# Adjacency stream repacked so that neighbouring units arrive in one double-width DMA, with ring placement, arrival counts and the load loop rewritten to match

A Trainium2 kernel in raw Bass, reviewed for correctness before it was run.

## The reference

~~~python
import numpy as np
import jax
import jax.numpy as jnp
def _softmax(x, axis=-1):
    return jax.nn.softmax(x, axis=axis)
def _gelu(x):
    return jax.nn.gelu(x, approximate=True)
def _silu(x):
    return jax.nn.silu(x)
def _sigmoid(x):
    return jax.nn.sigmoid(x)
def _layernorm(x, axis=-1, eps=1e-05):
    m = jnp.mean(x, axis=axis, keepdims=True)
    v = jnp.var(x, axis=axis, keepdims=True)
    return (x - m) / jnp.sqrt(v + eps)
def _scatter_add(tgt, idx, src, axis=0):
    return tgt.at[idx].add(src)
def _segment_sum(src, seg, n):
    return jax.ops.segment_sum(src, seg, n)
kernel_name = 'mk_adj_preln_d4_adj_r2_ef943c'
def setup_inputs(seed: int=0):
    np.random.seed(seed)
    _w = jnp.asarray
    def _rec_inputs():
        import jax
        import jax.numpy as jnp
        _gk = jax.random.key(seed)
        x = -0.000929 + 1 * jax.random.normal(jax.random.fold_in(_gk, 1), (8192, 64), jnp.float32)
        _a = jax.random.bernoulli(jax.random.fold_in(_gk, 2), 0.000488281, (8192, 8192))
        _a = jnp.logical_or(_a, jnp.eye(8192, dtype=bool))
        _af = _a.astype(jnp.float32)
        _af = _af * jax.random.uniform(jax.random.fold_in(_gk, 3), (8192, 8192), jnp.float32, 0.05, 1)
        adj = _af
        return (x, adj)
    x, adj = _rec_inputs()
    def _L0_gnn_setup():
        import jax, jax.numpy as jnp
        import numpy as np
        P_DROP = 0.1
        key = jax.random.key(seed)
        k1, k2, k3 = jax.random.split(key, 3)
        N, D = (8192, 64)
        x = jax.random.normal(k1, (N, D), dtype=jnp.float32)
        adj = jax.random.uniform(k2, (N, N), dtype=jnp.float32)
        u = jax.random.uniform(k3, (N, D), dtype=jnp.float32)
        return {'x': x, 'adj': adj, 'u': u}
    _L0_gnn_all = _L0_gnn_setup()
    _L0_gnn_in = {k: v for k, v in _L0_gnn_all.items() if k in ('u',)}
    del _L0_gnn_all
    def _L1_gnn_setup():
        import jax, jax.numpy as jnp
        import numpy as np
        N, D_IN, D_OUT = (8192, 64, 64)
        AVG_DEG = 32.0
        L2_EPS = 1e-12
        key = jax.random.key(seed)
        kx, ka, kw, kb = jax.random.split(key, 4)
        X = jax.random.normal(kx, (N, D_IN), dtype=jnp.float32)
        adj = (jax.random.uniform(ka, (N, N)) < AVG_DEG / N).astype(jnp.float32)
        bound = 1.0 / np.sqrt(2 * D_IN)
        W = jax.random.uniform(kw, (2 * D_IN, D_OUT), dtype=jnp.float32, minval=-bound, maxval=bound)
        b = jax.random.uniform(kb, (D_OUT,), dtype=jnp.float32, minval=-bound, maxval=bound)
        return {'X': X, 'adj': adj, 'W': W, 'b': b}
    _L1_gnn_all = _L1_gnn_setup()
    _L1_gnn_in = {k: v for k, v in _L1_gnn_all.items() if k in ('W', 'b')}
    del _L1_gnn_all
    def _L2_gnn_setup():
        import jax, jax.numpy as jnp
        import numpy as np
        N = 8192
        IN_C = 64
        OUT_C = 64
        key = jax.random.key(seed)
        k1, k2, k3 = jax.random.split(key, 3)
        g_data = jax.random.normal(k1, (N, IN_C), dtype=jnp.float32)
        g_adj = jax.random.uniform(k2, (N, N), dtype=jnp.float32)
        bound = 1.44 * np.sqrt(6.0 / (IN_C + OUT_C))
        W = jax.random.uniform(k3, (IN_C, OUT_C), dtype=jnp.float32, minval=-bound, maxval=bound)
        return {'g_data': g_data, 'g_adj': g_adj, 'W': W}
    _L2_gnn_all = _L2_gnn_setup()
    _L2_gnn_in = {k: v for k, v in _L2_gnn_all.items() if k in ('W',)}
    del _L2_gnn_all
    def _L3_gnn_setup():
        import jax, jax.numpy as jnp
        import numpy as np
        N = 8192
        F = 64
        O = 64
        key = jax.random.key(seed)
        k1, k2, k3 = jax.random.split(key, 3)
        features = jax.random.normal(k1, (N, F), dtype=jnp.float32)
        adj = jax.random.uniform(k2, (N, N), dtype=jnp.float32)
        W = jax.random.normal(k3, (O, 2 * F), dtype=jnp.float32)
        return {'features': features, 'adj': adj, 'W': W}
    _L3_gnn_all = _L3_gnn_setup()
    _L3_gnn_in = {k: v for k, v in _L3_gnn_all.items() if k in ('W',)}
    del _L3_gnn_all
    return {'x': x, 'adj': adj, 'L0_gnn_u': _L0_gnn_in['u'], 'L1_gnn_W': _L1_gnn_in['W'], 'L1_gnn_b': _L1_gnn_in['b'], 'L2_gnn_W': _L2_gnn_in['W'], 'L3_gnn_W': _L3_gnn_in['W']}
def reference(x, adj, L0_gnn_u, L1_gnn_W, L1_gnn_b, L2_gnn_W, L3_gnn_W):
    import jax
    import jax.numpy as jnp
    def _L0_gnn_ref(x, adj, u):
        import jax, jax.numpy as jnp
        import numpy as np
        P_DROP = 0.1
        keep = (u >= P_DROP).astype(x.dtype)
        x_drop = x * keep / (1.0 - P_DROP)
        return jnp.matmul(adj, x_drop)
    def _L1_gnn_ref(X, adj, W, b):
        import jax, jax.numpy as jnp
        import numpy as np
        N, D_IN, D_OUT = (8192, 64, 64)
        AVG_DEG = 32.0
        L2_EPS = 1e-12
        deg = jnp.clip(jnp.sum(adj, axis=1, keepdims=True) + 1.0, 1.0, None)
        h_neigh = (adj @ X + X) / deg
        concat = jnp.concatenate([X, h_neigh], axis=1)
        z = concat @ W + b
        out = jax.nn.relu(z)
        norm = jnp.linalg.norm(out, axis=1, keepdims=True)
        return out / jnp.maximum(norm, L2_EPS)
    def _L2_gnn_ref(g_data, g_adj, W):
        import jax, jax.numpy as jnp
        import numpy as np
        N = 8192
        IN_C = 64
        OUT_C = 64
        n = g_adj.shape[0]
        a = g_adj + jnp.eye(n, dtype=g_adj.dtype)
        deg = a.sum(axis=1)
        dinv = jnp.where(deg > 0, deg ** (-0.5), 0.0)
        a_norm = dinv[:, None] * a * dinv[None, :]
        out = a_norm @ g_data
        out = out @ W
        return out
    def _L3_gnn_ref(features, adj, W):
        import jax, jax.numpy as jnp
        import numpy as np
        N = 8192
        F = 64
        O = 64
        deg = jnp.sum(adj, axis=1, keepdims=True)
        neigh = adj @ features / (deg + 1.0)
        data = jnp.concatenate([features, neigh], axis=-1)
        return data @ W.T
    h = jnp.maximum(_layernorm(x, axis=-1), 0.0)
    x = x + _L0_gnn_ref(h, adj, L0_gnn_u)
    h = jnp.maximum(_layernorm(x, axis=-1), 0.0)
    x = x + _L1_gnn_ref(h, adj, L1_gnn_W, L1_gnn_b)
    h = jnp.maximum(_layernorm(x, axis=-1), 0.0)
    x = x + _L2_gnn_ref(h, adj, L2_gnn_W)
    h = jnp.maximum(_layernorm(x, axis=-1), 0.0)
    x = x + _L3_gnn_ref(h, adj, L3_gnn_W)
    return x
_drawn_inputs = setup_inputs
def setup_inputs(seed=0):
    import zlib
    import numpy as np
    out = dict(_drawn_inputs(seed))
    spreads = {}
    factors = {'L1_gnn_b': 4.111}
    for name, (base, spread) in spreads.items():
        noise = np.random.default_rng([zlib.crc32(name.encode()), seed]).standard_normal(out[name].shape)
        drawn = base * np.exp(spread * noise) if base else spread * noise
        out[name] = jnp.asarray(drawn.astype(out[name].dtype))
    for name, factor in factors.items():
        out[name] = (out[name] * factor).astype(out[name].dtype)
    return out
~~~

## The kernel before

This version passed the check below.

Parts that the change does not touch are left out, as marked.

~~~python
from contextlib import ExitStack
import concourse.bass as bass
from concourse import mybir
N = 8192
F = 64
P = 128
TILES = N // P
ROWS = 16
LAST = ROWS - 1
TPR = TILES // ROWS
COLS = TPR * P
FEATS = TPR * F
UNIT = TPR * COLS
RING = 12
QUARTERS = 4
HEAD = 4
LAYERS = 4
P_DROP = 0.1
LN_EPS = 1e-5
L2_EPS = 1e-12
LEAST_DEGREE = 2.0 ** -100
SINGLES = [list(range(LAST, b, -1)) for b in range(ROWS)]
PE_SUMS = [SINGLES[b][1:7 - b] for b in range(6)] + [[]] * (ROWS - 6)
DVE_SUMS = [[g for g in SINGLES[b] + list(range(b)) if g not in PE_SUMS[b]] for b in range(ROWS)]
FIRST_A = (((3, 1), (1, 1)), ((3, 2), (2, 1)), ((3, 3), (2, 2)))
FIRST_C = (((0, 0), (1, 0)), ((3, 0), (2, 0)))
SECOND_D = (((1, 0), (0, 0)), ((2, 0), (3, 0)), ((1, 1), (3, 1)), ((2, 1), (3, 2)), ((2, 2), (3, 3)))
# ... lines 28 to 31 left out
HEAD_PLACE = {2: upper, 3: lower}
GROUPS_AFTER = {b: [] for b in range(HEAD, ROWS)}
for quad in range(3):
    pending = list(range(4 * quad + 3))
    for b in range(4 * quad + 4, 4 * quad + 8):
        share = -(-len(pending) // (4 * quad + 8 - b))
        GROUPS_AFTER[b] = [(quad, r) for r in pending[:share]]
        pending = pending[share:]
FINAL_ROWS = [0, 1, 14, 13, 12] + list(range(2, 12))
GROUPS = [qr for b in range(HEAD, ROWS) for qr in GROUPS_AFTER[b]] + [(3, r) for r in FINAL_ROWS]
def group_sources(quad, r):
    return [g for g in range(4 * quad, 4 * quad + 4) if g > r]
ORDER = (list(range(ROWS)), list(range(LAST, -1, -1)), list(range(ROWS)),
         [0, 1, 15, 14, 13, 12] + list(range(2, 12)))
def rank(layer, b):
    return layer * ROWS + ORDER[layer].index(b)
PARTS = ([(1, b) for b in range(LAST)] + [(2, b) for b in range(LAST - 1, -1, -1)] +
         [(3, b) for b in range(LAST)])
TURNS_LATE = {4: [0], 5: [1, 2], 6: [3, 4]} | {b: [b - 2] for b in range(7, ROWS)}
TURNS = ([(1, b) for b in (14, 13, 12, 11, 15, 10, 9, 8, 7, 6, 5, 4, 3, 2, 1, 0)] +
        [(3, b) for b in range(ROWS)])
BANK_UP = {13: 0, 12: 2, 11: 4, 14: 3, 10: 1}
for b in range(9, -1, -1):
    BANK_UP[b] = BANK_UP[b + 5]
BANK_DOWN = {3: 0, 1: 3, 2: 2, 0: 4} | {b: (1, 0, 2)[(b - HEAD) % 3] for b in range(HEAD, ROWS)}
GROUP_BANKS = (3, 4)
def loads_in_order():
    out = []
    for b in range(ROWS):
        out += [(1, b, g) for g in SINGLES[b]] + [(1, b, g) for g in range(b - 1)] + [("diag", 1, b)]
        out += [(1, b, b - 1)] if b else []
    out += [(2, *upper(job)) for step in FIRST_A + FIRST_C for job in step]
    for b in range(LAST - 1 - HEAD, -1, -1):
        out += [(2, b, g) for g in range(LAST, b, -1)]
    out += [(3, *lower(job)) for step in FIRST_A + FIRST_C for job in step]
    for b in range(HEAD, ROWS):
        out += [(3, b, g) for g in range(b - 1)] + [("diag", 3, b), (3, b, b - 1)]
        out += [(4, r, g) for quad, r in GROUPS_AFTER[b] for g in group_sources(quad, r)]
    return out + [(4, r, g) for r in FINAL_ROWS for g in group_sources(3, r)]
LOADS = loads_in_order()
RING_LOADS = [key for key in LOADS if key[0] != "diag"]
PLACE = {key: n for n, key in enumerate(RING_LOADS)}
DIAGS = {key: n for n, key in enumerate(key for key in LOADS if key[0] == "diag")}
def units_let_go():
    out = list(RING_LOADS)
    for phase in (2, 3):
        at = PLACE[(phase, *HEAD_PLACE[phase](FIRST_A[0][0]))]
        ended = [(phase, *HEAD_PLACE[phase](job)) for step in SECOND_D for job in step]
        out[at:at + len(ended)] = ended
    return out
FREED = {key: n for n, key in enumerate(units_let_go())}
SUMMED = {key: n for n, key in enumerate((1, b, g) for b in range(ROWS) for g in DVE_SUMS[b])}
PROLOGUE = (3, 2, 1, 0)
ADDED = [1, 3, 2, 0] + list(range(HEAD, ROWS))
USED = [b for b in ADDED if b > 0]
def gnn_stack(nc, x_in, u_in, stream_in, w1_in, b1_in, w2_in, w3_in, x_out):
    fp32 = mybir.dt.float32
    ALU = mybir.AluOpType
    ACT = mybir.ActivationFunctionType
    X = mybir.AxisListType.X
    ctx = ExitStack()
    with ctx:
        def sbuf(name, shape):
            return ctx.enter_context(nc.sbuf_tensor(name, shape, fp32))
        def psum(name, shape):
            return ctx.enter_context(nc.psum_tensor(name, shape, fp32))
        def sem(name):
            return ctx.enter_context(nc.semaphore(name))
        x = sbuf("x", [P, TILES * F])
        h = [sbuf(f"h{i}", [P, TILES * F]) for i in range(2)]
        u = h[1]
        ring = [sbuf(f"ring{i}", [P, UNIT]) for i in range(RING)]
        diag = [sbuf(f"diag{i}", [P, UNIT]) for i in range(2)]
        y = sbuf("y", [P, ROWS * COLS])
        row_sum = sbuf("row_sum", [P, UNIT])
        row_total = [sbuf(f"row_total{i}", [P, 2 * COLS]) for i in range(2)]
        z_sb = sbuf("z_sb", [P, FEATS])
        centred = sbuf("centred", [P, FEATS])
        squares = sbuf("squares", [P, FEATS])
        scaled = [sbuf(f"scaled{i}", [P, FEATS]) for i in range(2)]
        ident = sbuf("ident", [P, P])
        picker = sbuf("picker", [P, 2 * F - 1])
        degree_rows = sbuf("degree_rows", [P, COLS])
        below = sbuf("below", [P, LAYERS, F])
        bias = sbuf("bias", [P, F])
        mean = sbuf("mean", [P, TILES // QUARTERS])
        to_root = sbuf("to_root", [P, TILES // QUARTERS])
        rooted = sbuf("rooted", [P, TILES // QUARTERS])
        inverse = sbuf("inverse", [P, TILES // QUARTERS])
        deg_to_root = sbuf("deg_to_root", [P, TILES])
        deg_rooted = sbuf("deg_rooted", [P, TILES])
        degree = sbuf("degree", [P, TILES])
        deg_clipped = sbuf("deg_clipped", [P, TILES])
        deg_clipped_inverse = sbuf("deg_clipped_inverse", [P, TILES])
        deg_inverse = sbuf("deg_inverse", [P, TILES])
        deg_rsqrt = sbuf("deg_rsqrt", [P, TILES])
        acc = [psum(f"acc{i}", [P, COLS]) for i in range(5)]
        Z = psum("Z", [P, FEATS])
        HT = psum("HT", [P, 2 * P])
        DEG = psum("DEG", [P, COLS])
        xu_loaded = [sem(f"xu_loaded{q}") for q in range(QUARTERS)]
        weights_loaded = sem("weights_loaded")
        consts_ready = sem("consts_ready")
        gp_step = sem("gp_step")
        unit_loaded = [sem(f"unit_loaded{i}") for i in range(RING)]
        diag_loaded = [sem(f"diag_loaded{i}") for i in range(2)]
        unit_freed = sem("unit_freed")
        unit_summed = sem("unit_summed")
        diag_used = sem("diag_used")
        diag_plus_one = sem("diag_plus_one")
        diag_freed = sem("diag_freed")
        diag_kept = sem("diag_kept")
        diag_restored = sem("diag_restored")
        head_done = sem("head_done")
        y_copied = sem("y_copied")
        part_copied = sem("part_copied")
        group_folded = sem("group_folded")
        last_copied = sem("last_copied")
        last_zeroed = sem("last_zeroed")
        z_done = sem("z_done")
        z_taken = sem("z_taken")
        total_ready = sem("total_ready")
        total_counted = sem("total_counted")
        deg_copied = sem("deg_copied")
        deg_turned = sem("deg_turned")
        deg_taken = sem("deg_taken")
        hT_done = sem("hT_done")
        hT_copied = sem("hT_copied")
        scaled_ready = sem("scaled_ready")
        sums_ready = sem("sums_ready")
        root_asked = sem("root_asked")
        root_done = sem("root_done")
        dve_step = sem("dve_step")
        h_ready = sem("h_ready")
        out_stored = sem("out_stored")
        block = ctx.enter_context(nc.Block())
        def own(buf, b):
            return buf[:, b * FEATS:(b + 1) * FEATS]
        def own_y(b, half=None):
            rows = slice(0, P) if half is None else slice(half * F, (half + 1) * F)
            return y[rows, b * COLS:(b + 1) * COLS]
        def half_of(bank, half):
            return acc[bank][half * F:(half + 1) * F, :]
        def by_tile(ap):
            return ap.rearrange("p (t f) -> p t f", f=F)
        def of_row(buf, b):
            return buf[:, b * TPR:(b + 1) * TPR]
        def source_tile(buf, k):
            return buf[:, k * COLS:(k + 1) * COLS]
        def slot(key):
            return ring[PLACE[key] % RING]
        def loaded(key):
            return unit_loaded[PLACE[key] % RING], 16 * (PLACE[key] // RING + 1)
        def diag_slot(phase, b):
            return diag[DIAGS["diag", phase, b] % 2]
        def diag_arrived(phase, b):
            n = DIAGS["diag", phase, b]
            return diag_loaded[n % 2], 16 * (n // 2 + 1)
        def freed(key):
            return unit_freed, FREED[key] + 1
        def diag_let_go(phase, b):
            return diag_freed, DIAGS["diag", phase, b] + 1
        def state(layer, b):
            return h_ready, 1 + PROLOGUE.index(b // TPR) if layer == 0 else QUARTERS + rank(layer - 1, b) + 1
        def crossing(unit):
            return (unit[:, 0:3 * (COLS + P)].rearrange("p (k c) -> p k c", k=3)[:, :, 0:P],
                    unit[:, 3 * (COLS + P):UNIT])
        def kept(b):
            at = ADDED.index(b) % 4 * COLS
            return (row_sum[:, at:at + 3 * P].rearrange("p (k c) -> p k c", k=3), row_sum[:, at + 3 * P:at + COLS])
        def diag_unit(b):
            return slot((3, b, b)) if b < HEAD else diag_slot(3, b)
        def diag_unit_arrived(b):
            return loaded((3, b, b)) if b < HEAD else diag_arrived(3, b)
        def plus_one(b):
            return diag_plus_one, ROWS + ADDED.index(b) + 1
        def restored(b):
            return diag_restored, ADDED.index(b) + 1
        def gathered(layer, b):
            place = ORDER[layer].index(b) + 1
            return (sums_ready, place) if layer == 1 else (y_copied, place + layer // 2 * ROWS)
        @block.sync
        def _(sp):
            quarter = TILES * F // QUARTERS
            for place, key in enumerate(LOADS):
                if place % 2 == 0 and place // 2 < QUARTERS:
                    q = PROLOGUE[place // 2]
                    part = slice(q * quarter, (q + 1) * quarter)
                    sp.dma_start(x[:, part], x_in[:, part]).then_inc(xu_loaded[q], 16)
                    sp.dma_start(u[:, part], u_in[:, part]).then_inc(xu_loaded[q], 16)
                if key[0] == "diag":
                    n = DIAGS[key]
                    if n >= 2:
                        sp.wait_ge(diag_freed, n - 1)
                    sp.dma_start(diag[n % 2][:, :], stream_in[key[2], key[2]]).then_inc(diag_loaded[n % 2], 16)
                else:
                    n = PLACE[key]
                    if n >= RING:
                        before = RING_LOADS[n - RING]
                        sp.wait_ge(*freed(before))
                        if before in SUMMED:
                            sp.wait_ge(unit_summed, SUMMED[before] + 1)
                    sp.dma_start(ring[n % RING][:, :],
                                 stream_in[key[1], key[2]]).then_inc(unit_loaded[n % RING], 16)
        @block.gpsimd
        def _(gp):
            nc.gpsimd.memset(own_y(LAST, 1), 0.0).then_inc(gp_step, 1)
            gp.wait_ge(gp_step, 1)
            nc.gpsimd.memset(ident[:, :], 0.0)
            nc.gpsimd.memset(picker[:, :], 0.0)
            nc.gpsimd.memset(below[:, 0, :], 0.0).then_inc(gp_step, 1)
            gp.wait_ge(gp_step, 2)
            nc.gpsimd.memset(picker[:, F - 1:F], 1.0)
            nc.gpsimd.affine_select(out=ident[:, :], in_=ident[:, :], compare_op=ALU.not_equal, fill=1.0,
                                    base=0, pattern=[[-1, P]], channel_multiplier=1)
            nc.gpsimd.affine_select(out=below[:, 0, :], in_=below[:, 0, :], compare_op=ALU.not_equal,
                                    fill=1.0, base=0, pattern=[[-1, F]],
                                    channel_multiplier=1).then_inc(gp_step, 1)
            gp.wait_ge(gp_step, 3)
            nc.gpsimd.affine_select(out=below[:, 0, :], in_=below[:, 0, :], compare_op=ALU.not_equal,
                                    fill=1.0, base=-F, pattern=[[-1, F]],
                                    channel_multiplier=1).then_inc(consts_ready, 1)
            gp.wait_ge(z_done, rank(1, LAST) + 1)
            nc.gpsimd.memset(own_y(LAST, 1), 0.0).then_inc(last_zeroed, 1)
            for b in ORDER[3]:
                gp.wait_ge(h_ready, QUARTERS + rank(3, b) + 1)
                gp.dma_start(x_out[:, b * FEATS:(b + 1) * FEATS], own(x, b)).then_inc(out_stored, 16)
            gp.wait_ge(out_stored, 16 * ROWS)
        @block.scalar
        def _(act):
            act.dma_start(below[0:F, 1, :], w1_in[F:2 * F, :]).then_inc(weights_loaded, 16)
            act.dma_start(below[F:2 * F, 1, :], w1_in[0:F, :]).then_inc(weights_loaded, 16)
            act.dma_start(below[0:F, 2, :], w2_in).then_inc(weights_loaded, 16)
            act.dma_start(below[F:2 * F, 2, :], w2_in).then_inc(weights_loaded, 16)
            act.dma_start(below[0:F, 3, :], w3_in[F:2 * F, :]).then_inc(weights_loaded, 16)
            act.dma_start(below[F:2 * F, 3, :], w3_in[0:F, :]).then_inc(weights_loaded, 16)
            act.dma_start(bias[:, :], b1_in.to_broadcast([P, F])).then_inc(weights_loaded, 16)
            roots = 0
            def root(out, in_):
                nonlocal roots
                roots += 1
                act.wait_ge(root_asked, roots)
                nc.scalar.activation(out, in_, ACT.Sqrt).then_inc(root_done, 1)
# ... lines 275 to 283 left out
            def copy_part(layer, b, bank, half):
                nc.scalar.copy(own_y(b, 1 if layer == 2 else 0), half_of(bank, half)).then_inc(part_copied, 1)
            def copy_hT(layer, b):
                act.wait_ge(hT_done, TURNS.index((layer, b)) + 1)
# ... lines 288 to 302 left out
            def restore_diag(b):
                if b == 0:
                    act.wait_ge(head_done, 4 + 1)
                else:
                    act.wait_ge(diag_used, ROWS + USED.index(b) + 1)
                (three, last), (to_three, to_last) = kept(b), crossing(diag_unit(b))
                nc.scalar.copy(to_three, three)
                nc.scalar.copy(to_last, last).then_inc(diag_restored, 1)
            for _ in PROLOGUE:
                root(rooted[:, :], to_root[:, :])
            for b in range(ROWS):
# ... lines 314 to 325 left out
                if b == 0:
                    act.wait_ge(diag_used, 1)
                else:
                    act.wait_ge(*freed((1, b, b - 1)))
                if b < LAST:
                    copy_y_both(b, b % 2, 2 + b % 2)
                else:
                    copy_y(b, b % 2, 0)
            norm_root()
# ... lines 335 to 337 left out
            for _ in range(4):
                norm_root()
            act.wait_ge(*freed((2, 14, 15)))
            copy_part(2, 14, BANK_UP[14], 1)
            norm_root()
            norm_root()
            act.wait_ge(*freed((2, 13, 14)))
            copy_part(2, 13, BANK_UP[13], 0)
            norm_root()
            norm_root()
            act.wait_ge(*freed((2, 12, 13)))
            copy_part(2, 12, BANK_UP[12], 0)
            act.wait_ge(*freed((2, 11, 12)))
            copy_part(2, 11, BANK_UP[11], 1)
            norm_root()
# ... lines 353 to 377 left out
            norm_root()
            act.wait_ge(*freed((3, 0, 0)))
            copy_part(3, 0, BANK_DOWN[0], 1)
            norm_root()
            act.wait_ge(*freed((3, 1, 1)))
            copy_part(3, 1, BANK_DOWN[1], 0)
            norm_root()
            act.wait_ge(*freed((3, 2, 2)))
            copy_part(3, 2, BANK_DOWN[2], 0)
            act.wait_ge(*freed((3, 3, 3)))
            copy_part(3, 3, BANK_DOWN[3], 1)
            for b in range(HEAD, ROWS):
# ... lines 390 to 392 left out
                if b > HEAD:
                    act.wait_ge(*diag_let_go(3, b - 1))
                    copy_part(3, b - 1, BANK_DOWN[b - 1], 1)
                act.wait_ge(*freed((3, b, b - 1)))
                copy_y(b, BANK_DOWN[b], 0)
                restore_diag(b)
# ... lines 399 to 404 left out
        def _(pe):
# ... lines 406 to 412 left out
            def alone(key, layer, low, high, first, last_low, last_high):
                for k in (0, 2):
                    J = key[2] * TPR + k
                    mm(low, 0, layer, J, source_tile(slot(key), k), first and k == 0, last_low and k == 2)
                    done = mm(high, 1, layer, J + 1, source_tile(slot(key), k + 1),
                              first and k == 0, last_high and k == 2)
                done.then_inc(unit_freed, 1)
            def both(key, layer, bank, first, first_next, last, last_next):
                for k in range(TPR):
                    J = key[2] * TPR + k
                    mm(bank, 0, layer, J, source_tile(slot(key), k), first and k == 0, last and k == TPR - 1)
                    done = mm(bank, 1, layer + 1, J, source_tile(slot(key), k),
                              first_next and k == 0, last_next and k == TPR - 1)
                done.then_inc(unit_freed, 1)
            def finish(layer, b):
# ... lines 428 to 430 left out
                elif b == LAST:
                    pe.wait_ge(sums_ready, ROWS + 1)
                else:
                    pe.wait_ge(group_folded, GROUPS.index((3, b)) + 1)
                if layer % 2:
                    pe.wait_ge(hT_copied, TURNS.index((layer, b)) + 1)
                if layer == 2 and b == LAST:
                    pe.wait_ge(last_zeroed, 1)
                if n >= 1:
# ... lines 440 to 444 left out
            def count_unit(key):
                b = key[1]
                pick = picker[:, F - 1 - b:2 * F - 1 - b]
                for k in (0, 2):
                    for half in range(2):
                        nc.tensor.matmul(DEG[half * F:(half + 1) * F, :], pick, source_tile(slot(key), k + half),
                                         start=key == (1, 0, PE_SUMS[0][0]) and k == 0, stop=False)
            def count_total(b):
                pick = picker[:, F - 1 - b:2 * F - 1 - b]
# ... lines 454 to 465 left out
            def turn_own(layer, b):
                n = TURNS.index((layer, b))
                pe.wait_ge(scaled_ready, n + 1)
                if n >= 1:
                    pe.wait_ge(hT_copied, n)
                else:
                    pe.wait_ge(deg_taken, 1)
                for k in range(2):
                    columns = slice(k * P, (k + 1) * P)
                    mm_t = nc.tensor.transpose(HT[:, columns], scaled[n % 2][:, columns], ident[:, :])
                mm_t.then_inc(hT_done, 1)
            def head_first(phase, step, behind=None):
                banks = BANK_UP if phase == 2 else BANK_DOWN
                for k in range(TPR):
                    for half, job in enumerate(step):
                        b, g = HEAD_PLACE[phase](job)
                        key = (phase, b, g)
                        if k == 0:
                            await_unit(key, phase - 1)
                            if b == g:
                                pe.wait_ge(*plus_one(b))
                        done = mm(banks[b], half, phase - 1, g * TPR + k, source_tile(slot(key), k),
                                  k == 0 and job[1] == min(job[0], 1), k == TPR - 1 and job[1] == 0)
                        if k == TPR - 1 and job[1] == 0:
                            done.then_inc(head_done, 1)
                        elif k == TPR - 1 and b == g:
                            done.then_inc(diag_used, 1)
                    if k == 1 and behind is not None:
                        behind()
            def head_second(phase, step, behind=None):
                banks = BANK_UP if phase == 2 else BANK_DOWN
                for k in range(TPR):
                    for half, job in enumerate(step):
                        b, g = HEAD_PLACE[phase](job)
                        key = (phase, b, g)
                        if k == 0:
                            await_unit(key, phase)
                            if b == g:
                                pe.wait_ge(*restored(b))
                        done = mm(banks[b], half, phase, g * TPR + k, source_tile(slot(key), k),
                                  k == 0 and job[1] == 0, k == TPR - 1 and job[1] == job[0])
                        if k == TPR - 1:
                            done.then_inc(unit_freed, 1)
                    if k == 1 and behind is not None:
                        behind()
            pe.wait_ge(consts_ready, 1)
            for b in range(ROWS):
                low, high = b % 2, 2 + b % 2
                if b >= 2:
                    pe.wait_ge(*gathered(0, b - 2))
                for i, g in enumerate(SINGLES[b]):
                    await_unit((1, b, g), 0)
                    if g in PE_SUMS[b]:
                        count_unit((1, b, g))
                    alone((1, b, g), 0, low, high, i == 0, False, b > 0 and g == b + 1)
                    if i == 0 and b > 0:
                        finish(0, b - 1)
                        count_total(b - 1)
                if b >= 2:
                    pe.wait_ge(part_copied, PARTS.index((1, b - 2)) + 1)
                for g in range(b - 1):
                    await_unit((1, b, g), 0, 1)
                    both((1, b, g), 0, low, b == LAST and g == 0, g == 0, False, False)
                    if b == LAST and g == 0:
                        finish(0, b - 1)
# ... lines 531 to 564 left out
            for k in (0, 1):
                J = LAST * TPR + k
# ... lines 567 to 602 left out
            for b in range(HEAD, ROWS):
# ... lines 604 to 612 left out
                for i, g in enumerate(range(b - 1)):
                    await_unit((3, b, g), 2, 3)
                    both((3, b, g), 2, bank, i == 0, i == 0, False, False)
                    if unfinished:
                        finish(2, unfinished.pop())
                    if i < len(turns):
                        turn_own(3, turns[i])
                pe.wait_ge(*diag_arrived(3, b))
# ... lines 621 to 633 left out
                both((3, b, b - 1), 2, bank, False, False, True, False)
                unfinished.append(b)
                for quad, r in GROUPS_AFTER[b]:
                    n = GROUPS.index((quad, r))
                    if n < 2:
                        pe.wait_ge(part_copied, PARTS.index((3, 1)) + 1)
                    else:
                        pe.wait_ge(group_folded, n - 1)
                    sources = group_sources(quad, r)
# ... lines 643 to 649 left out
            for place, r in enumerate(FINAL_ROWS):
                if place == 2:
# ... lines 652 to 654 left out
                    for k in (0, 1):
                        J = LAST * TPR + k
# ... lines 657 to 659 left out
                    finish(3, ended.pop())
                    ended.append(LAST)
                n = GROUPS.index((3, r))
                pe.wait_ge(group_folded, n - 1)
                sources = group_sources(3, r)
                for i, g in enumerate(sources):
                    await_unit((4, r, g), 3)
                    alone((4, r, g), 3, GROUP_BANKS[n % 2], GROUP_BANKS[n % 2], i == 0,
                          g == sources[-1], g == sources[-1])
                    if place < 2:
                        if i == 1:
                            turn_own(3, 14 + place)
                    if ended:
                        finish(3, ended.pop())
                ended.append(r)
            finish(3, ended.pop())
        @block.vector
        def _(dve):
# ... lines 678 to 690 left out
            def ask_root_of(out, in_, least):
                nonlocal roots
                roots += 1
                nc.vector.tensor_scalar(out, in_, least, None, ALU.max).then_inc(root_asked, 1)
            def layer_norm(xs, cen, sq, n, meanwhile=None):
                m, v = mean[:, 0:n], inverse[:, 0:n]
# ... lines 697 to 706 left out
            def prologue(q):
                size = TILES * F // QUARTERS
                part = slice(q * size, (q + 1) * size)
                cen, sq = row_sum[:, 0:size], row_sum[:, size:2 * size]
                n = TILES // QUARTERS
                dve.wait_ge(xu_loaded[q], 32)
                layer_norm(x[:, part], cen, sq, n)
                chain(nc.vector.tensor_scalar(inverse[:, 0:n], inverse[:, 0:n], 1.0 / (1.0 - P_DROP), None, ALU.mult))
                chain(nc.vector.scalar_tensor_tensor(out=by_tile(h[0][:, part]), in0=by_tile(cen), scalar=0.0,
                                                     in1=spread(inverse[:, 0:n]), op0=ALU.max, op1=ALU.mult))
                nc.vector.scalar_tensor_tensor(out=h[0][:, part], in0=u[:, part], scalar=P_DROP, in1=h[0][:, part],
                                               op0=ALU.is_ge, op1=ALU.mult).then_inc(h_ready, 1)
# ... lines 719 to 729 left out
            def next_states(layer, b, scale=None, meanwhile=None):
# ... lines 731 to 734 left out
                nc.vector.scalar_tensor_tensor(out=by_tile(own(h[(layer + 1) % 2], b)), in0=by_tile(centred[:, :]),
                                               scalar=0.0, in1=spread(v), op0=ALU.max,
                                               op1=ALU.mult).then_inc(h_ready, 1)
                dve.wait_ge(*state(layer + 1, b))
# ... lines 739 to 742 left out
            def gather_1(b):
# ... lines 744 to 747 left out
                elif b > LAST - 1 - HEAD:
                    dve.wait_ge(head_done, {14: 1, 13: 2, 12: 4, 11: 3}[b])
                    dve.wait_ge(part_copied, PARTS.index((1, b)) + 1)
                    fresh, put_by = half_of(BANK_UP[b], {14: 0, 13: 1, 12: 1, 11: 0}[b]), own_y(b, 0)
                else:
                    dve.wait_ge(*freed((2, b, b + 1)))
                    dve.wait_ge(part_copied, PARTS.index((1, b)) + 1)
                    fresh, put_by = half_of(BANK_UP[b], 0), own_y(b, 0)
                nc.vector.tensor_tensor(own_y(b, 0), fresh, put_by, ALU.add).then_inc(sums_ready, 1)
            def end_layer_1(b, meanwhile=None, meanwhile_again=None):
# ... lines 758 to 760 left out
                chain(nc.vector.scalar_tensor_tensor(out=squares[:, :], in0=z_sb[:, :], scalar=0.0, in1=z_sb[:, :],
                                                     op0=ALU.max, op1=ALU.mult))
                chain(nc.vector.tensor_reduce(mean[:, 0:TPR], by_tile(squares[:, :]), X, ALU.add))
                ask_root_of(to_root[:, 0:TPR], mean[:, 0:TPR], L2_EPS ** 2)
# ... lines 765 to 768 left out
                chain(nc.vector.scalar_tensor_tensor(out=by_tile(z_sb[:, :]), in0=by_tile(z_sb[:, :]), scalar=0.0,
                                                     in1=spread(inverse[:, 0:TPR]), op0=ALU.max, op1=ALU.mult))
                chain(nc.vector.tensor_tensor(own(x, b), z_sb[:, :], own(x, b), ALU.add))
                next_states(1, b, scale=of_row(deg_rsqrt, b), meanwhile=meanwhile_again)
# ... lines 773 to 776 left out
            def end_layer_3(b):
                scaled_z(3, b, deg_inverse)
                nc.vector.tensor_tensor(own(x, b), z_sb[:, :], own(x, b), ALU.add).then_inc(h_ready, 1)
                dve.wait_ge(h_ready, QUARTERS + rank(3, b) + 1)
            def sum_unit(key, count):
                dve.wait_ge(*loaded(key))
                before = row_sum[:, :] if count > 1 else slot(count_first)[:, :]
                nc.vector.tensor_tensor(row_sum[:, :], before, slot(key)[:, :],
                                        ALU.add).then_inc(unit_summed, 1 if count > 1 else 2)
                dve.wait_ge(unit_summed, SUMMED[key] + 1)
            def sum_diag(b):
                dve.wait_ge(*diag_arrived(1, b))
# ... lines 789 to 806 left out
            def degrees():
# ... lines 808 to 811 left out
                dve.wait_ge(deg_taken, 1)
                chain(nc.vector.tensor_scalar(deg_clipped[:, :], degree[:, :], 1.0, None, ALU.max))
                ask_root_of(deg_to_root[:, :], degree[:, :], LEAST_DEGREE)
            def degree_factors():
# ... lines 816 to 821 left out
            def scale_own(layer, b):
# ... lines 823 to 825 left out
                nc.vector.tensor_tensor(by_tile(scaled[n % 2][:, :]), by_tile(own(h[layer % 2], b)),
                                        spread(of_row(deg_clipped if layer == 1 else degree, b)),
                                        ALU.mult).then_inc(scaled_ready, 1)
            def fold_group(quad, r):
                n = GROUPS.index((quad, r))
                dve.wait_ge(*freed((4, r, group_sources(quad, r)[-1])))
                dve.wait_ge(part_copied, PARTS.index((3, r)) + 1)
                bank = GROUP_BANKS[n % 2]
# ... lines 834 to 836 left out
            def gather_last():
# ... lines 838 to 840 left out
                nc.vector.tensor_tensor(own_y(LAST, 0), half_of(bank, 1), own_y(LAST, 0),
                                        ALU.add).then_inc(sums_ready, 1)
            for q in PROLOGUE:
                prologue(q)
            for b in range(ROWS):
                units = [(1, b, g) for g in DVE_SUMS[b]]
                count_first = units[0]
                for i, key in enumerate(units[1:], 1):
                    if i == 1:
                        dve.wait_ge(*loaded(count_first))
                    if i == len(units) - 1:
                        sum_diag(b)
                    sum_unit(key, i)
                    if i == 5 and b > 0:
                        end_layer_0(b - 1)
                        add_one(b - 1)
# ... lines 857 to 866 left out
            scale_own(1, LAST)
            gather_1(15)
            end_layer_1(15, lambda: gather_1(14), lambda: gather_1(13))
            end_layer_1(14, lambda: gather_1(12), lambda: gather_1(11))
            for b in (13, 12, 11):
                end_layer_1(b)
            for b in range(LAST - 1 - HEAD, -1, -1):
                if b < LAST - 1 - HEAD:
                    end_layer_1(b + 1)
                scale_own(1, b)
                gather_1(b)
            for r in ADDED[:HEAD]:
                add_one_again(r)
            end_layer_1(0)
            for b in range(HEAD):
                end_layer_2(b)
            scale_own(3, 0)
            for b in range(HEAD, ROWS):
                add_one_again(b)
                for r in TURNS_LATE[b + 1] if b < LAST else [14]:
                    scale_own(3, r)
                end_layer_2(b)
                for quad, r in GROUPS_AFTER[b]:
                    fold_group(quad, r)
            scale_own(3, LAST)
            fold_group(3, 0)
            end_layer_3(0)
            fold_group(3, 1)
            gather_last()
            end_layer_3(1)
            end_layer_3(LAST)
            for r in FINAL_ROWS[2:]:
                fold_group(3, r)
                end_layer_3(r)
def kernel(x, adj, L0_gnn_u, L1_gnn_W, L1_gnn_b, L2_gnn_W, L3_gnn_W):
    import numpy as np
    import concourse.bacc as bacc
    from concourse.bass_utils import run_bass_kernel_spmd
    a = np.asarray(adj).reshape(P, ROWS, TPR, P, ROWS, TPR).transpose(1, 4, 3, 5, 2, 0)
    arrays = {
        "x_in": np.asarray(x).reshape(P, TILES * F),
        "u_in": np.asarray(L0_gnn_u).reshape(P, TILES * F),
        "stream_in": a.reshape(ROWS, ROWS, P, UNIT),
        "w1_in": np.asarray(L1_gnn_W),
        "b1_in": np.asarray(L1_gnn_b).reshape(1, F),
        "w2_in": np.asarray(L2_gnn_W),
        "w3_in": np.asarray(L3_gnn_W).T,
    }
    arrays = {name: np.ascontiguousarray(v) for name, v in arrays.items()}
    nc = bacc.Bacc("TRN2", target_bir_lowering=False, num_devices=1, dynamic_dma_scratch_size=2048)
    args = [nc.dram_tensor(name, v.shape, mybir.dt.from_np(v.dtype), kind="ExternalInput").ap()
            for name, v in arrays.items()]
    out = nc.dram_tensor("x_out", (P, TILES * F), mybir.dt.float32, kind="ExternalOutput").ap()
    gnn_stack(nc, *args, out)
    got = run_bass_kernel_spmd(nc, [arrays], core_ids=[0])
    return got.results[0]["x_out"].reshape(N, F)
~~~

## The change

The stream of adjacency units is loaded in larger DMAs: two consecutive units of the same row whose source rows form an even/odd pair come in as one transfer of 2 * UNIT columns. The DRAM layout becomes [ROWS, ROWS // 2, P, 2 * UNIT], so a pair is one contiguous row per partition. The twelve ring buffers become one tensor, so a pair can fill two adjacent slots. Placement (PLACE) is separated from order of use (USE), and each transfer signals only the semaphore of its first slot.

~~~diff
--- before.py
+++ after.py
@@ -69,14 +69,39 @@
         out += [(4, r, g) for quad, r in GROUPS_AFTER[b] for g in group_sources(quad, r)]
     return out + [(4, r, g) for r in FINAL_ROWS for g in group_sources(3, r)]
 LOADS = loads_in_order()
 RING_LOADS = [key for key in LOADS if key[0] != "diag"]
-PLACE = {key: n for n, key in enumerate(RING_LOADS)}
+USE = {key: n for n, key in enumerate(RING_LOADS)}
+def transfers_in_order():
+    out, n = [], 0
+    for key in LOADS:
+        if key[0] == "diag":
+            out.append([key])
+            continue
+        before = out[-1][0] if out and len(out[-1]) == 1 else ("diag",)
+        if before[0] == key[0] and before[1] == key[1] and before[2] ^ 1 == key[2] and (n - 1) % RING != RING - 1:
+            out[-1] = sorted([before, key])
+        else:
+            out.append([key])
+        n += 1
+    return out
+TRANSFERS = transfers_in_order()
+PLACED = [key for transfer in TRANSFERS for key in transfer if key[0] != "diag"]
+PLACE = {key: n for n, key in enumerate(PLACED)}
+def arrivals():
+    out, told = {}, [0] * RING
+    for transfer in TRANSFERS:
+        if transfer[0][0] != "diag":
+            first = PLACE[transfer[0]] % RING
+            told[first] += 1
+            out |= {key: (first, told[first]) for key in transfer}
+    return out
+ARRIVALS = arrivals()
 DIAGS = {key: n for n, key in enumerate(key for key in LOADS if key[0] == "diag")}
 def units_let_go():
     out = list(RING_LOADS)
     for phase in (2, 3):
-        at = PLACE[(phase, *HEAD_PLACE[phase](FIRST_A[0][0]))]
+        at = USE[(phase, *HEAD_PLACE[phase](FIRST_A[0][0]))]
         ended = [(phase, *HEAD_PLACE[phase](job)) for step in SECOND_D for job in step]
         out[at:at + len(ended)] = ended
     return out
 FREED = {key: n for n, key in enumerate(units_let_go())}
@@ -99,9 +124,9 @@
             return ctx.enter_context(nc.semaphore(name))
         x = sbuf("x", [P, TILES * F])
         h = [sbuf(f"h{i}", [P, TILES * F]) for i in range(2)]
         u = h[1]
-        ring = [sbuf(f"ring{i}", [P, UNIT]) for i in range(RING)]
+        ring = sbuf("ring", [P, RING * UNIT])
         diag = [sbuf(f"diag{i}", [P, UNIT]) for i in range(2)]
         y = sbuf("y", [P, ROWS * COLS])
         row_sum = sbuf("row_sum", [P, UNIT])
         row_total = [sbuf(f"row_total{i}", [P, 2 * COLS]) for i in range(2)]
@@ -178,11 +203,13 @@
             return buf[:, b * TPR:(b + 1) * TPR]
         def source_tile(buf, k):
             return buf[:, k * COLS:(k + 1) * COLS]
         def slot(key):
-            return ring[PLACE[key] % RING]
+            at = PLACE[key] % RING * UNIT
+            return ring[:, at:at + UNIT]
         def loaded(key):
-            return unit_loaded[PLACE[key] % RING], 16 * (PLACE[key] // RING + 1)
+            first, count = ARRIVALS[key]
+            return unit_loaded[first], 16 * count
         def diag_slot(phase, b):
             return diag[DIAGS["diag", phase, b] % 2]
         def diag_arrived(phase, b):
             n = DIAGS["diag", phase, b]
@@ -212,28 +239,29 @@
             return (sums_ready, place) if layer == 1 else (y_copied, place + layer // 2 * ROWS)
         @block.sync
         def _(sp):
             quarter = TILES * F // QUARTERS
-            for place, key in enumerate(LOADS):
-                if place % 2 == 0 and place // 2 < QUARTERS:
-                    q = PROLOGUE[place // 2]
+            for place, transfer in enumerate(TRANSFERS):
+                if place < QUARTERS:
+                    q = PROLOGUE[place]
                     part = slice(q * quarter, (q + 1) * quarter)
                     sp.dma_start(x[:, part], x_in[:, part]).then_inc(xu_loaded[q], 16)
                     sp.dma_start(u[:, part], u_in[:, part]).then_inc(xu_loaded[q], 16)
-                if key[0] == "diag":
-                    n = DIAGS[key]
+                b, g = transfer[0][1], transfer[0][-1]
+                source = stream_in[b, g // 2][:, g % 2 * UNIT:(g % 2 + len(transfer)) * UNIT]
+                if transfer[0][0] == "diag":
+                    n = DIAGS[transfer[0]]
                     if n >= 2:
                         sp.wait_ge(diag_freed, n - 1)
-                    sp.dma_start(diag[n % 2][:, :], stream_in[key[2], key[2]]).then_inc(diag_loaded[n % 2], 16)
-                else:
-                    n = PLACE[key]
-                    if n >= RING:
-                        before = RING_LOADS[n - RING]
-                        sp.wait_ge(*freed(before))
-                        if before in SUMMED:
-                            sp.wait_ge(unit_summed, SUMMED[before] + 1)
-                    sp.dma_start(ring[n % RING][:, :],
-                                 stream_in[key[1], key[2]]).then_inc(unit_loaded[n % RING], 16)
+                    sp.dma_start(diag[n % 2][:, :], source).then_inc(diag_loaded[n % 2], 16)
+                    continue
+                n = PLACE[transfer[0]]
+                for before in PLACED[max(n - RING, 0):max(n - RING + len(transfer), 0)]:
+                    sp.wait_ge(*freed(before))
+                    if before in SUMMED:
+                        sp.wait_ge(unit_summed, SUMMED[before] + 1)
+                at = n % RING * UNIT
+                sp.dma_start(ring[:, at:at + len(transfer) * UNIT], source).then_inc(unit_loaded[n % RING], 16)
         @block.gpsimd
         def _(gp):
             nc.gpsimd.memset(own_y(LAST, 1), 0.0).then_inc(gp_step, 1)
             gp.wait_ge(gp_step, 1)
@@ -902,12 +930,13 @@
     import numpy as np
     import concourse.bacc as bacc
     from concourse.bass_utils import run_bass_kernel_spmd
     a = np.asarray(adj).reshape(P, ROWS, TPR, P, ROWS, TPR).transpose(1, 4, 3, 5, 2, 0)
+    a = a.reshape(ROWS, ROWS // 2, 2, P, UNIT).transpose(0, 1, 3, 2, 4)
     arrays = {
         "x_in": np.asarray(x).reshape(P, TILES * F),
         "u_in": np.asarray(L0_gnn_u).reshape(P, TILES * F),
-        "stream_in": a.reshape(ROWS, ROWS, P, UNIT),
+        "stream_in": a.reshape(ROWS, ROWS // 2, P, 2 * UNIT),
         "w1_in": np.asarray(L1_gnn_W),
         "b1_in": np.asarray(L1_gnn_b).reshape(1, F),
         "w2_in": np.asarray(L2_gnn_W),
         "w3_in": np.asarray(L3_gnn_W).T,
~~~

## The check

The check is the build for the chip, then a run in the instruction-level simulator with its race detector on. The run must end, and the outputs must be finite and agree with the reference within bounds. The ways it can end:

A. it passes
B. a data race: two accesses to the same memory (SBUF, PSUM or DRAM) that nothing orders, a PSUM bank conflict among them
C. a semaphore race: a wait that different increments can meet, or an increment or clear that is not ordered with a wait and can change what the wait sees
D. deadlock or hang: instructions wait on each other for ever, whether the build finds the cycle, the simulator stops, or the run times out
E. NaN or inf turns up in an output or on the way
F. wrong values: finite, but they differ from the reference by more than the check allows
G. a read of memory that was never written or still holds another tile's data, or an access out of bounds
H. the build refuses the kernel: no space, an operand or instruction that the hardware rules do not allow, or a check of the builder such as low-precision accumulation
I. the chip stops the program with an error

## The review, before the run

**Source address of each transfer (least trust).** The new loop computes one source for every kind of transfer: `b, g = transfer[0][1], transfer[0][-1]`, then `stream_in[b, g // 2][:, g % 2 * UNIT:...]`.
- A ring key is `(phase, b, g)`, so index 1 is the row and index -1 the source. That is right.
- A diagonal key is `("diag", phase, b)`, built as `("diag", 1, b)` and `("diag", 3, b)`. Index 1 is then the phase and index -1 the row.
- The old line was `stream_in[key[2], key[2]]`, block (b, b). The new one fetches block (1, b) for the phase-1 diagonals and (3, b) for the phase-3 ones.
- For `("diag", 1, 5)` it reads `stream_in[1, 2][:, UNIT:2 * UNIT]`, which is block (1, 5), not (5, 5).
- Only b = 1 in phase 1 is right. The phase-3 diagonals start at HEAD = 4, so all twelve are wrong. The phase-3 diagonals of rows 0 to 3 travel as ring keys `(3, b, b)` and are correct.

**Effect.** Indices stay in bounds (row 1 or 3, pair 0 to 7). Shape is [P, UNIT] and every byte is written, so neither the builder nor the simulator objects.
- Blocks (b, b) hold the self-loops that `jnp.eye` forces, with weights 0.05 to 1 (mean about 0.53).
- Fifteen of sixteen row blocks lose their self-loops in layer 0 and gain unrelated edges. A row has only about four other edges, so this is a large error.
- `sum_diag` also puts the wrong block into the degrees.
- Everything stays finite: weights are non-negative and the clips (`LEAST_DEGREE`, `ALU.max`) remain.

**Host layout.** The reshape to (ROWS, ROWS // 2, 2, P, UNIT) and transpose (0, 1, 3, 2, 4) put an even g in columns 0:UNIT and the odd one after it. `sorted([before, key])` gives the same order in the ring, so descending pairs such as 15, 14 land correctly.

**Ring wrap.** `(n - 1) % RING != RING - 1` forbids a pair that starts in slot 11. In row 1, unit 7 is at place 23 (slot 11) and unit 6 at 24, so they stay single. Diagonals break adjacency because "diag" never equals a phase.

**Reuse of slots.** A pair at place n waits for `freed` and, where needed, `unit_summed` of both PLACED[n-12] and PLACED[n-11]. The slice is empty on the first lap. FREED still follows order of use, and `units_let_go` now indexes by USE, as it must.

**Arrival counts.** A transfer adds 16 to the semaphore of its first slot, and ARRIVALS gives both keys that slot and count. The next transfer on that semaphore reuses the same first slot and waits for its occupant to be freed. Two DMAs on one semaphore are therefore never in flight together, even when pairing shifts between laps.

**Deadlock.** Phase 1 has 240 ring loads, so phase 2 starts in slot 0. With the mapping implied by `diag_unit`, the phase-3 head's consecutive rows differ, so its ten units stay single; no pair can join phases. After the phase-2 head, (2,10,14) and (2,10,15) sit at places 250 and 251 and wait only for places 238 and 239, from phase 1. Later pairs wait on head units that `SECOND_D` frees without needing later loads. `add_one_again` for rows 0 to 3 follows `gather_1(0)`, when all phase-2 units are freed, so the ten phase-3 head units can arrive.

**Space and operands.** The ring is 12 * 2048 * 4 = 96 KiB per partition, as before. `slot` now returns a slice of a tensor, which the later slices and `rearrange` in `crossing` accept. The x and u loads keep their four quarters at transfers 0 to 3 and their waits of 32.

**Numerics.** No arithmetic was changed.

Chances: A 3%, B 1%, C 1%, D 2%, E 1%, F 90%, G 1%, H 1%, I 0%.
Forecast: F

## The result

The version gave wrong values.

~~~text
output 0 (8192, 64): relative error 3.334e-01 (under 2e-2 is asked for); farthest at (3330, 44): -30.315841674804688 for 3.5408339500427246
~~~

## The repair

A later version passed the same check. Against the failing version:

~~~diff
--- before.py
+++ after.py
@@ -240,21 +240,23 @@
         @block.sync
         def _(sp):
             quarter = TILES * F // QUARTERS
             for place, transfer in enumerate(TRANSFERS):
                 if place < QUARTERS:
                     q = PROLOGUE[place]
                     part = slice(q * quarter, (q + 1) * quarter)
                     sp.dma_start(x[:, part], x_in[:, part]).then_inc(xu_loaded[q], 16)
                     sp.dma_start(u[:, part], u_in[:, part]).then_inc(xu_loaded[q], 16)
-                b, g = transfer[0][1], transfer[0][-1]
+                kind, b, g = transfer[0]
+                if kind == "diag":
+                    b = g
                 source = stream_in[b, g // 2][:, g % 2 * UNIT:(g % 2 + len(transfer)) * UNIT]
-                if transfer[0][0] == "diag":
+                if kind == "diag":
                     n = DIAGS[transfer[0]]
                     if n >= 2:
                         sp.wait_ge(diag_freed, n - 1)
                     sp.dma_start(diag[n % 2][:, :], source).then_inc(diag_loaded[n % 2], 16)
                     continue
                 n = PLACE[transfer[0]]
                 for before in PLACED[max(n - RING, 0):max(n - RING + len(transfer), 0)]:
                     sp.wait_ge(*freed(before))
                     if before in SUMMED:
~~~

## Why

**The fault.** `TRANSFERS` mixes two shapes of key. A ring key is `(phase, b, g)`; a diagonal key is `("diag", phase, b)`. The failing load loop unpacks both with one line, `b, g = transfer[0][1], transfer[0][-1]`. For a ring key that gives row and source block. For a diagonal key it gives the phase as `b` and the row as `g`.

The next line, `source = stream_in[b, g // 2][:, g % 2 * UNIT:(g % 2 + len(transfer)) * UNIT]`, then addresses block (phase, row). The version before had `stream_in[key[2], key[2]]`, which is block (row, row).

**Counting.**
- `loads_in_order` lists sixteen diagonals with phase 1, for rows 0 to 15. They fetch blocks (1, 0) to (1, 15), and only row 1 comes out right.
- It lists twelve with phase 3, for rows 4 to 15. They fetch (3, 4) to (3, 15), and none is right.
- So 27 of the 28 diagonal loads bring the wrong block. The phase-3 diagonals of rows 0 to 3 are ring keys `(3, b, b)` and are loaded correctly.

**Why nothing objects earlier.** The wrong source has the same shape, [P, UNIT], and lies inside the tensor. The DMA waits for the same `diag_freed` count and raises the same `diag_loaded` semaphore. Ordering, counts and written bytes are unaffected, so the first thing to show is the values.

**Why they differ so much.** The reference forces self-loops with `jnp.logical_or(_a, jnp.eye(8192, dtype=bool))`, and each gets a weight between 0.05 and 1. All of them lie in the diagonal blocks. A row has on average about four other edges (8192 × 0.000488281). Fetching another row's block drops the self-loop and puts in edges that belong elsewhere. `sum_diag` waits for the same phase-1 unit, so by its name and place the degree sums take in the wrong block too; the rest of its body is left out above.

The message reports a relative error of 3.334e-01 where under 2e-2 is asked for. Its farthest element, row 3330, is 52 × 64 + 2: partition 52, tile 2, row block 0. That block's phase-1 diagonal was fetched from (1, 0).

**The repair.** `kind, b, g = transfer[0]` names the three fields. `if kind == "diag":` followed by `b = g` sets both block indices to the row. The source becomes `stream_in[g, g // 2]` with the half chosen by `g % 2`, which is block (g, g) in the paired layout. This cures the fault: the right bytes are fetched, and no wait or bound of the check is altered. The second test, now `if kind == "diag":` in place of `if transfer[0][0] == "diag":`, only uses the new name.

The repair shown leaves the rest of the change as it was: pairing, `PLACED`, `ARRIVALS`, the single ring tensor, the slot waits and the host transpose. Since that version passed, none of these caused the failure.

**Not settled.** No run isolates a layer or a phase. How much of the error comes from lost self-loops, from foreign edges and from wrong degrees is not shown, nor why row 3330 is the farthest.

## On a chip

It would harm a chip in the same way: the DMA descriptors would name valid but wrong DRAM blocks, and the program would finish with finite wrong numbers and no error. This rests on the code, where the address is computed when the program is built; no chip run is shown.

## The review in hindsight

The review was right and chose F. The deciding step was to write out both key shapes and put each through the shared unpacking line: "A diagonal key is `("diag", phase, b)`, built as `("diag", 1, b)` and `("diag", 3, b)`. Index 1 is then the phase and index -1 the row." Comparing this with the removed `stream_in[key[2], key[2]]` made the loss plain. The worked case `("diag", 1, 5)` confirmed it with numbers.

Checking that the wrong index stays in bounds and keeps its shape spoke against G and H. Checking that the weights are non-negative and the clips remain spoke against E. Noting that the diagonal holds the forced self-loops pointed to an error well above the bound.

The parts it cleared, such as the ring wrap, the arrival counts and the host layout, were left unchanged by the repair and passed. Its account names the phase-1 effect mainly for layer 0; the lines that apply the wrongly loaded diagonal units in other layers are left out above, so this is no error.

## What to carry to other kernels

When a loop that handled two kinds of record in separate branches is merged so that one line unpacks both, write out a record of each kind and evaluate the shared line by hand against the address the old branch used. A wrong index into a DRAM input that the kernel does not write, in bounds and with the right shape, gives the build, the semaphores and the race detector nothing to object to; in the run it shows in the compared values. Tuples that keep the same meaning at different positions are the place to look first.
